# A change to a kernel

A Trainium2 kernel in raw Bass. Each change is traced through the code before it is run; then its result is given, and at the end why.

## The inputs

From the reference program:

~~~python
kernel_name = 'mk_gnn_preln_d2_gnn_r64_4d50fd'
~~~

The reference program's inputs, by name, type and shape:

~~~text
x: float32 [100000, 128]
src: int32 [150000]
dst: int32 [150000]
edge_attr_16: float32 [3300000, 16]
L0_gnn_Wl1: float32 [128, 128]
L0_gnn_bl1: float32 [128]
L0_gnn_Wr1: float32 [128, 128]
L0_gnn_Wl2: float32 [128, 128]
L0_gnn_bl2: float32 [128]
L0_gnn_Wr2: float32 [128, 128]
L0_gnn_Wl3: float32 [128, 128]
L0_gnn_bl3: float32 [128]
L0_gnn_Wr3: float32 [128, 128]
L1_gnn_W1: float32 [128, 128]
L1_gnn_b1: float32 [128]
L1_gnn_W2: float32 [128, 128]
L1_gnn_b2: float32 [128]
L1_gnn_W3: float32 [128, 128]
L1_gnn_b3: float32 [128]
~~~

## The kernel

This version passes the check below. Parts that the changes do not touch are left out, as marked.

~~~python
from contextlib import ExitStack
import numpy as np
import concourse.bass as bass
from concourse import mybir
F32 = mybir.dt.float32
F16 = mybir.dt.float16
BF16 = mybir.dt.bfloat16
I32 = mybir.dt.int32
ALU = mybir.AluOpType
ACT = mybir.ActivationFunctionType
AX = mybir.AxisListType
P = 128
N = 100000
D = 128
E = 150000
RPP = 4
BLOCK = P * RPP
BLOCKS = -(-N // BLOCK)
NPAD = BLOCKS * BLOCK
TAIL = (N - (BLOCKS - 1) * BLOCK) // RPP
UN = 4
TURNS = BLOCKS // UN
GROUPS = 3
GSTART = [0, 171, 342, BLOCK]
GW = [GSTART[j + 1] - GSTART[j] for j in range(GROUPS)]
TILES = BLOCKS * GROUPS
GB = -(-TILES // P)
ROW = 300
ROWS = E // ROW
CAP = P - 1
COLS = BLOCKS * RPP
HALF = COLS // 2
KEY0 = 8500000.0
NOKEY = -16000000.0
OOB = 200000
CHP, CHW = 125, E // 125
ET = -(-E // P)
EPS = 1e-5
HT = 12
HTURNS = TILES // HT
GT = 4
assert BLOCKS % UN == 0 and TILES % HT == 0 and ET % GT == 0 and E % ROW == 0
C_IOTA, C_ID, C_LO, C_W, C_GS, C_LOWER = 0, COLS, COLS + P, COLS + P + GB, COLS + P + 2 * GB, COLS + P + 2 * GB + 3
C_ALL = C_LOWER + P
def shape_constants():
    c = np.zeros((P, C_ALL), np.float32)
    c[:, C_IOTA:C_IOTA + COLS] = np.arange(COLS)
    c[:, C_ID:C_ID + P] = np.eye(P)
    g = np.arange(GB)[None, :] * P + np.arange(P)[:, None]
    c[:, C_LO:C_LO + GB] = BLOCK * (g // GROUPS) + np.array(GSTART)[g % GROUPS]
    c[:, C_W:C_W + GB] = np.where(g < TILES, np.array(GW)[g % GROUPS], 0)
    c[:, C_GS:C_GS + GROUPS] = GSTART[:GROUPS]
    c[:, C_LOWER:C_LOWER + P] = np.tril(np.ones((P, P)), -1)
    return c
NORM, SAGE1, SAGE2, SAGE3, GCN1, GCN2, GCN3 = range(7)
LAYERS = [SAGE1, SAGE2, SAGE3, GCN1, GCN2, GCN3]
SAGES = [SAGE1, SAGE2, SAGE3]
STAGES = {
# ... lines 59 to 80 left out
}
def done(stage, phase, turn):
    unit, phases = STAGES[stage]
    return (turn + ((1 if stage == "gathered" else 2) + TURNS * list(phases).index(phase))) * unit
def before(stage, phase, turn):
    unit, phases = STAGES[stage]
    ahead = len([p for p in phases if p < phase])
    return (turn + ((0 if stage == "gathered" else 1) + TURNS * ahead)) * unit
def build(nc, x, src, dst, consts, sage_w, sage_b, gcn_w, gcn_b, out):
    h_a = nc.dram_tensor("h_a", [NPAD, D], F32, kind="Internal").ap()
    h_b = nc.dram_tensor("h_b", [NPAD, D], F32, kind="Internal").ap()
    residual = nc.dram_tensor("residual", [NPAD, D], F32, kind="Internal").ap()
    agg = nc.dram_tensor("agg", [NPAD, D], F32, kind="Internal").ap()
    H_IN = {SAGE1: h_a, SAGE2: h_b, SAGE3: h_a, GCN1: h_b, GCN2: h_a, GCN3: h_b}
    H_OUT = {NORM: h_a, SAGE1: h_b, SAGE2: h_a, SAGE3: h_b, GCN1: h_a, GCN2: h_b}
    def rows(array, block):
        v = array.rearrange("(s p i) d -> s p (i d)", p=P, i=RPP)
        return v[bass.ds(block, 1)].rearrange("s p f -> (s p) f")
    def tail_rows(array):
        return array[(BLOCKS - 1) * BLOCK:N, :].rearrange("(p i) d -> p (i d)", i=RPP)
    with ExitStack() as ctx:
        def sb(name, shape, dt=F32):
            return ctx.enter_context(nc.sbuf_tensor(name, shape, dt))
        def sem(name):
            return ctx.enter_context(nc.semaphore(name))
        bank = [ctx.enter_context(nc.psum_tensor(f"bank{k}", [P, 512], F32)) for k in range(8)]
# ... lines 107 to 110 left out
        iota16 = sb("iota16", [P, COLS], F16)
# ... lines 112 to 126 left out
        deg_in = sb("deg_in", [P, COLS])
        deg_out = sb("deg_out", [P, COLS])
        flag = sb("flag", [1, 1], I32)
        def four(name, shape, dt=F32):
            return [sb(f"{name}{k}", shape, dt) for k in range(UN)]
# ... lines 132 to 141 left out
        mv = four("mv", [P, RPP, 2])
        std = four("std", [P, RPP])
        scale = four("scale", [P, RPP])
        shift = four("shift", [P, RPP])
        s = {name: [sem(f"{name}{k}") for k in range(UN)] for name in STAGES}
        s_cst, s_w, s_edges, s_first = sem("s_cst"), sem("s_w"), sem("s_edges"), sem("s_first")
        s_clear, s_firstb, s_rows, s_win = sem("s_clear"), sem("s_firstb"), sem("s_rows"), sem("s_win")
        s_chk, s_chksum, s_flag, s_ready = sem("s_chk"), sem("s_chksum"), sem("s_flag"), sem("s_ready")
        s_top, s_slots = sem("s_top"), sem("s_slots")
        s_keys, s_keys_t = sem("s_keys"), sem("s_keys_t")
        s_oh = [sem(f"s_oh{k}") for k in range(4)]
        s_oh_used = [sem(f"s_oh_used{k}") for k in range(4)]
        s_h4, s_h4_out = sem("s_h4"), sem("s_h4_out")
        s_hist, s_sq, s_sqrt, s_tables = sem("s_hist"), sem("s_sq"), sem("s_sqrt"), sem("s_tables")
        s_dve, s_passed = sem("s_dve"), {e: sem(f"s_passed_{e}") for e in ("sp", "pool", "dve")}
        s_gload, s_zero, s_stage, s_eq = sem("s_gload"), sem("s_zero"), sem("s_stage"), sem("s_eq")
        s_spread, s_tot, s_new = sem("s_spread"), sem("s_tot"), sem("s_new")
        s_gath = [sem(f"s_gath{n}") for n in range(len(LAYERS))]
        s_scat = [sem(f"s_scat{n}") for n in range(len(LAYERS))]
        PREP_W = GB * ROW * 2
        win_dst = sb("win_dst", [P, GB, 2 * ROW + 1], I32)
        win_src = sb("win_src", [P, GB, 2 * ROW], I32)
        wa = sb("wa", [P, PREP_W])
        wb = sb("wb", [P, PREP_W])
        keys = sb("keys", [P, PREP_W])
# ... lines 167 to 171 left out
        oh_p = [sb(f"oh_p{k}", [P, P], F16) for k in range(4)]
        oh_c = [sb(f"oh_c{k}", [P, COLS], F16) for k in range(4)]
        oh_q = [sb(f"oh_q{k}", [P, P], F16) for k in range(4)]
        oh_d = [part[k][:, 0:HALF].bitcast(F16) for k in range(4)]
        oh_r = sb("oh_r", [P, TILES, RPP], F16)
# ... lines 177 to 196 left out
        src_p, src_c, dst_p = [keys[:, (k + 1) * GB * P:(k + 1) * GB * P + TILES] for k in range(3)]
        dst_c = ku[3][:, 0:TILES]
        top8 = sb("top8", [P, GB, 8])
        block = ctx.enter_context(nc.Block())
        def for_blocks(eng, stages, phase):
            most = max(a for a, _ in stages)
            for k in range(most):
                for a, stage in stages:
                    if k >= most - a:
                        n = k - (most - a)
                        stage(n // UN, n % UN, n, False)
            def turn(t, last):
                for k in range(UN):
                    for a, stage in stages:
                        up, slot = divmod(k + a, UN)
                        if last and t + up >= TURNS:
                            continue
                        stage(t + up, slot, t * UN + (k + a), last and t + up == TURNS - 1 and slot == UN - 1)
            peeled = 1 if most <= UN else 2
            with eng.Fori(0, TURNS - peeled) as t:
                turn(t, False)
            for t in range(TURNS - peeled, TURNS):
                turn(t, True)
# ... lines 220 to 235 left out
        def credit(eng, names):
            for name in names:
                for k in range(UN):
                    eng.sem_inc(s[name][k], STAGES[name][0])
        @block.sync
        def _(sp):
# ... lines 242 to 257 left out
            def phase(ph, general):
                if ph != NORM:
                    for k in range(UN):
                        sp.wait_ge(s["stored"][k], before("stored", ph, 0))
                if ph == GCN3:
                    for k in range(UN):
                        sp.wait_ge(s["res_stored"][k], done("res_stored", SAGE3, TURNS - 1))
                if ph != NORM and general:
                    sp.wait_ge(s_scat[LAYERS.index(ph)], 16 * ET)
                def load(t, k, b, last):
                    if ph == NORM:
                        sp.wait_ge(s["out_ready"][k], before("out_ready", ph, t))
                        if last:
                            sp.dma_start(x_rows[k][0:TAIL, :], tail_rows(x)).then_inc(s["x_loaded"][k], 16)
                        else:
                            sp.dma_start(x_rows[k][:, :], rows_x(b)).then_inc(s["x_loaded"][k], 16)
                        return
                    sp.wait_ge(s["summed"][k], before("summed", ph, t))
                    sp.dma_start(x_rows[k][:, :], rows(H_IN[ph], b)).then_inc(s["x_loaded"][k], 16)
                    if general:
                        sp.dma_start(onehot[k][:, :], rows(agg, b)).then_inc(s["agg_loaded"][k], 16)
                def load_residual(t, k, b, last):
                    if ph == SAGE3:
                        sp.wait_ge(s["res_stored"][k], before("res_stored", ph, t))
                        passed(sp, "sp")
                        sp.wait_ge(s["out_ready"][k], before("out_ready", ph, t))
                        passed(sp, "sp")
                        if last:
                            sp.dma_start(res_rows[k][0:TAIL, :], tail_rows(x)).then_inc(s["res_loaded"][k], 16)
                        else:
                            sp.dma_start(res_rows[k][:, :], rows_x(b)).then_inc(s["res_loaded"][k], 16)
                    if ph == GCN3:
                        sp.wait_ge(s["combined"][k], before("combined", ph, t))
                        sp.dma_start(res_rows[k][:, :], rows(residual, b)).then_inc(s["res_loaded"][k], 16)
                def store(t, k, b, last):
                    if ph == SAGE3:
                        sp.wait_ge(s["res_added"][k], done("res_added", ph, t))
                        sp.dma_start(rows(residual, b), res_rows[k][:, :]).then_inc(s["res_stored"][k], 16)
                    sp.wait_ge(s["out_ready"][k], done("out_ready", ph, t))
                    if ph != GCN3:
                        sp.dma_start(rows(H_OUT[ph], b), result[k][:, :]).then_inc(s["stored"][k], 16)
                    elif last:
                        sp.dma_start(tail_rows(out), result[k][0:TAIL, :]).then_inc(s["stored"][k], 16)
                    else:
                        sp.dma_start(rows_out(b), result[k][:, :]).then_inc(s["stored"][k], 16)
                if ph == NORM:
                    stages = [(3, load), (0, store)]
                elif ph in (SAGE3, GCN3):
                    stages = [(5, load), (3, load_residual), (0, store)]
                else:
                    stages = [(5, load), (0, store)]
                for_blocks(sp, stages, ph)
            def whole_blocks(array):
                return array[0:(BLOCKS - 1) * BLOCK, :]
            def rows_x(b):
                return rows(whole_blocks(x), b)
            def rows_out(b):
                return rows(whole_blocks(out), b)
            phase(NORM, False)
            def fast():
                for ph in LAYERS:
                    phase(ph, False)
                for k in range(UN):
                    sp.wait_ge(s["stored"][k], done("stored", GCN3, TURNS - 1))
            def general():
                sp.wait_ge(s_clear, 2)
                for a, g in ((src, g_src), (dst, g_dst)):
                    sp.dma_start(g[0:P - 1, :], a[0:(P - 1) * ET].rearrange("(p w) -> p w", p=P - 1)).then_inc(s_gload, 16)
                    sp.dma_start(g[P - 1:P, 0:E - (P - 1) * ET], a[(P - 1) * ET:E].rearrange("(p w) -> p w", p=1)).then_inc(s_gload, 16)
                for ph in LAYERS:
                    for k in range(UN):
                        sp.wait_ge(s["stored"][k], before("stored", ph, 0))
                    sp.wait_ge(s_clear, 3 + LAYERS.index(ph))
                    with sp.Fori(0, BLOCKS) as b:
                        sp.dma_start(rows(agg, b), onehot[0][:, :]).then_inc(s_zero, 16)
                        sp.wait_ge(s_zero, (b + (1 + BLOCKS * LAYERS.index(ph))) * 16)
                        passed(sp, "sp")
                    phase(ph, True)
                for k in range(UN):
                    sp.wait_ge(s["stored"][k], done("stored", GCN3, TURNS - 1))
            if_slots(sp, fast, general)
        @block.gpsimd
        def _(pool):
            pool.wait_ge(s_rows, 1)
            for g in range(GB):
                for half in range(2):
                    at = bass.IndirectOffsetOnAxis(ap=row_idx[:, 2 * g + half:2 * g + half + 1], axis=0)
                    for array, win in ((dst, win_dst), (src, win_src)):
                        pool.indirect_dma_start(win[:, g, half * ROW:(half + 1) * ROW], None,
                                                array.rearrange("(r w) -> r w", w=ROW), at,
                                                bounds_check=ROWS - 1, oob_is_err=False).then_inc(s_win, 16)
            def fast():
                for ph in LAYERS:
                    for k in range(UN):
                        pool.wait_ge(s["stored"][k], before("stored", ph, 0))
                    def gather(t, k, b, last):
                        pool.wait_ge(s["idx_staged"][k], done("idx_staged", ph, t))
                        passed(pool, "pool")
                        pool.wait_ge(s["summed"][k], before("summed", ph, t))
                        passed(pool, "pool")
                        for j in range(GROUPS):
                            pool.indirect_dma_start(slot_rows[k][:, j, :], None, H_IN[ph][:, :],
                                                    bass.IndirectOffsetOnAxis(ap=idx[k][:, j:j + 1], axis=0),
                                                    bounds_check=N - 1, oob_is_err=False).then_inc(s["gathered"][k], 16)
                    for_blocks(pool, [(0, gather)], ph)
            def general():
                for ph in LAYERS:
                    n = LAYERS.index(ph)
                    pool.wait_ge(s_zero, 16 * BLOCKS * (n + 1))
                    with pool.Fori(0, ET) as e:
                        pool.wait_ge(s_stage, e + (1 + n * ET))
                        passed(pool, "pool")
                        pool.indirect_dma_start(slot_rows[0][:, 0, :], None, H_IN[ph][:, :],
                                                bass.IndirectOffsetOnAxis(ap=idx[0][:, 0:1], axis=0),
                                                bounds_check=N - 1, oob_is_err=False).then_inc(s_gath[n], 16)
                        pool.indirect_dma_start(slot_rows[0][:, 1, :], None, agg[:, :],
                                                bass.IndirectOffsetOnAxis(ap=idx[0][:, 1:2], axis=0),
                                                bounds_check=N - 1, oob_is_err=False).then_inc(s_gath[n], 16)
                        pool.wait_ge(s_new, e + (1 + n * ET))
                        passed(pool, "pool")
                        pool.indirect_dma_start(agg[:, :], bass.IndirectOffsetOnAxis(ap=idx[1][:, 0:1], axis=0),
                                                slot_rows[1][:, 0, :], None,
                                                bounds_check=N - 1, oob_is_err=False).then_inc(s_scat[n], 16)
            if_slots(pool, fast, general)
        @block.scalar
        def _(act):
            credit(act, ["idx_staged", "xt_out", "prod_out", "std", "out_ready"])
            def phase(ph, general):
                def stage_idx(t, k, b, last):
                    if not (ph == SAGE1 and isinstance(t, int) and t == 0):
                        act.wait_ge(s["gathered"][k], before("gathered", ph, t))
                    act.copy(idx[k][:, :], slot_src[:, bass.ds(b * GROUPS, GROUPS)]).then_inc(s["idx_staged"][k], 1)
                def rows_out_t(t, k, b, last):
                    act.wait_ge(s["summed"][k], done("summed", ph, t))
                    act.wait_ge(s["dense"][k], before("dense", ph, t))
                    act.copy(xt_sb[k][:, :], x_t[k % 2][:, :]).then_inc(s["xt_out"][k], 1)
                def prod_out(t, k, b, last):
                    act.wait_ge(s["dense"][k], done("dense", ph, t))
                    if ph == SAGE3:
                        act.wait_ge(s["res_added"][k], before("res_added", ph, t))
                    for i in range(RPP):
                        at = slice(i * D, (i + 1) * D)
                        last_op = act.activation(part[k][:, at], prod[k % 2][:, at], ACT.Copy,
                                                 scale=inv_deg[:, bass.ds(b * RPP + i, 1)])
                    last_op.then_inc(s["prod_out"][k], 1)
                def deviation(t, k, b, last):
                    act.wait_ge(s["stats"][k], done("stats", ph, t))
                    act.wait_ge(s["rstd"][k], before("rstd", ph, t))
                    act.activation(std[k][:, :], mv[k][:, :, 1], ACT.Sqrt, bias=eps[:, 0:1]).then_inc(s["std"][k], 1)
                def finish(t, k, b, last):
                    act.wait_ge(s["stored"][k], before("stored", ph, t))
                    if ph in (NORM, SAGE3):
                        act.wait_ge(s["rstd"][k], done("rstd", ph, t))
                        rows_in = x_rows if ph == NORM else res_rows
                        for i in range(RPP):
                            at = slice(i * D, (i + 1) * D)
                            last_op = act.activation(result[k][:, at], rows_in[k][:, at], ACT.Relu,
                                                     bias=shift[k][:, i:i + 1], scale=scale[k][:, i:i + 1])
                        last_op.then_inc(s["out_ready"][k], 1)
                    elif ph in SAGES:
                        act.wait_ge(s["combined"][k], done("combined", ph, t))
                        act.activation(result[k][:, :], part[k][:, :], ACT.Relu).then_inc(s["out_ready"][k], 1)
                    else:
                        act.wait_ge(s["combined"][k], done("combined", ph, t))
                        for i in range(RPP):
                            at = slice(i * D, (i + 1) * D)
                            last_op = act.activation(result[k][:, at], part[k][:, at], ACT.Relu,
                                                     scale=norm_src[:, bass.ds(b * RPP + i, 1)])
                        last_op.then_inc(s["out_ready"][k], 1)
                if ph == NORM:
                    act.wait_ge(s_ready, 1)
                    for_blocks(act, [(1, deviation), (0, finish)], ph)
                    return
                if ph == SAGE3:
                    stages = [(7, stage_idx), (3, rows_out_t), (2, prod_out), (1, deviation), (0, finish)]
                elif ph in SAGES:
                    stages = [(6, stage_idx), (2, rows_out_t), (1, prod_out), (0, finish)]
                elif ph != GCN3:
                    stages = [(6, stage_idx), (2, rows_out_t), (0, finish)]
                else:
                    stages = [(6, stage_idx), (2, rows_out_t)]
                if general:
                    stages = stages[1:]
                for_blocks(act, stages, ph)
            phase(NORM, False)
            def roots():
                act.wait_ge(s_sq, 1)
                act.activation(norm_dst[:, :], deg_in[:, :], ACT.Sqrt).then_inc(s_sqrt, 1)
                act.activation(norm_src[:, :], deg_out[:, :], ACT.Sqrt).then_inc(s_sqrt, 1)
                act.wait_ge(s_tables, 1)
            def fast():
                roots()
                for ph in LAYERS:
                    phase(ph, False)
            def general():
                roots()
                for ph in LAYERS:
                    phase(ph, True)
            if_slots(act, fast, general)
        @block.vector
        def _(dve):
            credit(dve, ["onehot", "sum_out", "combined", "res_added", "moments", "stats", "inverse", "scaled", "rstd"])
            dve.sem_inc(s_h4_out, 1)
            count = [0]
            def start(ins):
                count[0] += 1
                ins.then_inc(s_dve, 1)
            def settle():
                dve.wait_ge(s_dve, count[0])
            def step(ins):
                start(ins)
                settle()
            def begin():
                start(dve.memset(eps[:, :], EPS))
                dve.memset(wb[:, 0:CHW].bitcast(I32), OOB).then_inc(s_clear, 1)
# ... lines 473 to 495 left out
            def check_edges():
                dve.wait_ge(s_edges, 64)
                step(dve.tensor_tensor(e_tmp, e_dst, e_next, ALU.is_gt))
                step(dve.tensor_reduce(check3[0:CHP, 0:1], e_tmp, AX.X, ALU.add))
                step(dve.tensor_tensor(e_tmp, e_dst, e_next, ALU.not_equal))
                step(dve.tensor_tensor(e_tmp2, e_dst, e_src, ALU.is_equal))
                step(dve.tensor_tensor_reduce(e_tmp, e_tmp, e_tmp2, 1.0, 0.0, ALU.mult, ALU.add, check3[0:CHP, 1:2]))
            def make_keys():
                dve.wait_ge(s_win, 16 * 4 * GB)
                lo = cst[:, C_LO:C_LO + GB].unsqueeze(2).to_broadcast([P, GB, 2 * ROW])
                width = cst[:, C_W:C_W + GB].unsqueeze(2).to_broadcast([P, GB, 2 * ROW])
                w_dst, w_next, w_src = win_dst[:, :, 0:2 * ROW], win_dst[:, :, 1:2 * ROW + 1], win_src[:, :, :]
                kept, loop, key = w3(wa), w3(wb), w3(keys)
                step(dve.tensor_tensor(kept, w_dst, w_next, ALU.not_equal))
                step(dve.tensor_tensor(loop, w_dst, w_src, ALU.is_equal))
                step(dve.tensor_tensor(loop, kept, loop, ALU.mult))
                step(dve.tensor_tensor(key, w_dst, lo, ALU.subtract))
                step(dve.tensor_tensor(kept, key, width, ALU.is_lt))
                step(dve.scalar_tensor_tensor(kept, key, 0.0, kept, ALU.is_ge, ALU.mult))
                step(dve.tensor_tensor(kept, kept, loop, ALU.is_gt))
                step(dve.tensor_reduce(small[:, 0:GB], kept, AX.X, ALU.add))
                step(dve.tensor_scalar(small[:, GB:2 * GB], small[:, 0:GB], float(CAP), None, ALU.is_gt))
                dve.tensor_reduce(check3[:, 2:3], small[:, GB:2 * GB], AX.X, ALU.add).then_inc(s_chk, 1)
                step(dve.tensor_scalar(key, key, float(N), KEY0, ALU.mult, ALU.subtract))
                step(dve.tensor_tensor(key, key, w_src, ALU.add))
                step(dve.tensor_tensor(key, key, kept, ALU.mult))
                step(dve.tensor_scalar(kept, kept, 1.0, -NOKEY, ALU.subtract, ALU.mult))
                step(dve.tensor_tensor(key, key, kept, ALU.add))
                dve.wait_ge(s_chksum, 1)
                step(dve.tensor_copy(counts3[:, 0:3], bank[1][0:1, 0:3]))
                step(dve.tensor_scalar(counts3[:, 4:5], counts3[:, 1:2], float(N), None, ALU.is_equal))
                step(dve.tensor_tensor(counts3[:, 3:4], counts3[:, 0:1], counts3[:, 2:3], ALU.add))
                step(dve.tensor_scalar(counts3[:, 5:6], counts3[:, 3:4], 0.0, None, ALU.is_equal))
                dve.tensor_tensor(flag[:, :], counts3[:, 4:5], counts3[:, 5:6], ALU.mult).then_inc(s_flag, 1)
            def cut_biases():
                dve.wait_ge(s_w, 16 * 15)
                for r in range(3):
                    at = slice(32 * r, 32 * r + 1)
                    four_times = b_parts[at, :, :].rearrange("r l (i d) -> r l i d", i=RPP)
                    for i in range(RPP):
                        start(dve.tensor_copy(four_times[:, :, i, :], b_row[at, :, :]))
                    if r < 2:
                        step(dve.tensor_copy(b_cut[:, :, :], b_row[:, :, :]))
                        step(dve.tensor_tensor(b_row[:, :, :], b_row[:, :, :], b_cut[:, :, :], ALU.subtract))
            def pick_slots():
                key = w3(keys)
                dve.sem_inc(s_top, 2 * GB + 1)
                with dve.Fori(0, P // 8) as r:
# ... lines 544 to 549 left out
                    for g in range(GB):
                        dve.match_replace(key[:, g, :], top8[:, g, :], key[:, g, :], NOKEY).then_inc(s_top, 1)
                    dve.tensor_copy(top[:, :, bass.ds(r * 8, 8)], top8[:, :, :]).then_inc(s_top, 1)
                dve.wait_ge(s_top, (P // 8 + 1) * (2 * GB + 1))
                dve.sem_inc(s_keys, 1)
# ... lines 555 to 568 left out
                step(dve.scalar_tensor_tensor(rest, fix, -float(N), rest, ALU.mult, ALU.add))
                step(dve.tensor_scalar(gone, place, 0.0, None, ALU.is_lt))
                start(dve.scalar_tensor_tensor(slot_place[:, :], gone, -2000.0, place, ALU.mult, ALU.add))
                step(dve.scalar_tensor_tensor(rest, gone, float(OOB), rest, ALU.mult, ALU.add))
                dve.tensor_copy(slot_src[:, :], rest).then_inc(s_slots, 1)
                dve.wait_ge(s_slots, 1)
            def table_places(number_p, number_c, number, t1, t2):
                start(dve.tensor_scalar(t1, number, 2, P - 1, ALU.logical_shift_right, ALU.bitwise_and))
                step(dve.tensor_scalar(t2, number, 9, 2, ALU.logical_shift_right, ALU.logical_shift_left))
                step(dve.tensor_copy(number_p, t1))
                step(dve.tensor_scalar(t1, number, RPP - 1, None, ALU.bitwise_and))
                step(dve.tensor_tensor(number_c, t2, t1, ALU.add))
            def count_slots():
                t1, t2 = kt[0].bitcast(I32)[:, 0:TILES], kt[1].bitcast(I32)[:, 0:TILES]
                table_places(src_p, src_c, slot_src[:, 0:TILES], t1, t2)
                by_group = slot_place[:, 0:TILES].rearrange("p (b j) -> p b j", j=GROUPS)
                start_of = cst[:, C_GS:C_GS + GROUPS].unsqueeze(1).to_broadcast([P, BLOCKS, GROUPS])
                step(dve.tensor_tensor(kt[2][:, 0:TILES].rearrange("p (b j) -> p b j", j=GROUPS), by_group, start_of, ALU.add))
                step(dve.tensor_copy(t1, kt[2][:, 0:TILES]))
                start(dve.tensor_scalar(t2, t1, 2, None, ALU.arith_shift_right))
                step(dve.tensor_scalar(t1, t1, RPP - 1, None, ALU.bitwise_and))
                start(dve.tensor_copy(dst_p, t2))
                step(dve.tensor_copy(dst_c, t1))
                step(dve.tensor_tensor(oh_r[:, :, :], dst_c.unsqueeze(2).to_broadcast([P, TILES, RPP]),
                                       iota[:, 0:RPP].unsqueeze(1).to_broadcast([P, TILES, RPP]), ALU.is_equal))
                with dve.Fori(0, HTURNS) as h:
                    for u in range(HT):
                        k, n = u % 4, u // 4
                        dve.wait_ge(s_oh_used[k], h * (HT // 4) + (n + 1))
                        dve.tensor_scalar(oh_q[k][:, :], iota16[:, 0:P], dst_p[:, bass.ds(h * HT + u, 1)], None, ALU.is_equal)
                        dve.tensor_scalar(oh_p[k][:, :], iota16[:, 0:P], src_p[:, bass.ds(h * HT + u, 1)], None, ALU.is_equal)
                        dve.tensor_scalar(oh_c[k][:, :], iota16[:, :], src_c[:, bass.ds(h * HT + u, 1)], None, ALU.is_equal)\
                           .then_inc(s_oh[k], 1)
                    dve.wait_ge(s_h4, h + 1)
                    dve.tensor_copy(deg_in[:, bass.ds(h * 4 * RPP, 4 * RPP)], bank[4][:, 0:4 * RPP]).then_inc(s_h4_out, 1)
                dve.wait_ge(s_h4_out, HTURNS + 1)
                dve.wait_ge(s_hist, 1)
                start(dve.tensor_scalar(deg_in[:, :], deg_in[:, :], 1.0, None, ALU.add))
                start(dve.tensor_scalar(deg_out[:, 0:HALF], bank[6][:, 0:HALF], 1.0, None, ALU.add))
                step(dve.tensor_scalar(deg_out[:, HALF:COLS], bank[7][:, 0:HALF], 1.0, None, ALU.add))
            def count_edges():
                dve.memset(wa[:, 0:2 * ET].bitcast(I32), OOB).then_inc(s_clear, 1)
                dve.wait_ge(s_gload, 64)
                table_places(g_sp, g_sc, g_src, g_t1, g_t2)
                table_places(g_dp, g_dc, g_dst, g_t1, g_t2)
                step(dve.tensor_copy(g_dstf, g_dst))
                with dve.Fori(0, ET // GT) as h:
                    for k in range(GT):
                        dve.wait_ge(s_oh_used[k], h + 1)
                        dve.tensor_scalar(oh_p[k][:, :], iota16[:, 0:P], g_sp[:, bass.ds(h * GT + k, 1)], None, ALU.is_equal)
                        dve.tensor_scalar(oh_c[k][:, :], iota16[:, :], g_sc[:, bass.ds(h * GT + k, 1)], None, ALU.is_equal)
                        dve.tensor_scalar(oh_q[k][:, :], iota16[:, 0:P], g_dp[:, bass.ds(h * GT + k, 1)], None, ALU.is_equal)
                        dve.tensor_scalar(oh_d[k], iota16[:, :], g_dc[:, bass.ds(h * GT + k, 1)], None, ALU.is_equal)\
                           .then_inc(s_oh[k], 1)
                dve.wait_ge(s_hist, 1)
                for c in range(2):
                    at = slice(c * HALF, (c + 1) * HALF)
                    start(dve.tensor_scalar(deg_in[:, at], bank[4 + c][:, 0:HALF], 1.0, None, ALU.max))
                    step(dve.tensor_scalar(deg_out[:, at], bank[6 + c][:, 0:HALF], 1.0, None, ALU.max))
            def norms():
                dve.sem_inc(s_sq, 1)
                step(dve.reciprocal(inv_deg[:, :], deg_in[:, :]))
                dve.wait_ge(s_sqrt, 2)
                dve.reciprocal(norm_dst[:, :], norm_dst[:, :]).then_inc(s_tables, 1)
                dve.reciprocal(norm_src[:, :], norm_src[:, :]).then_inc(s_tables, 1)
                dve.wait_ge(s_tables, 2)
            def add_messages(ph):
# ... lines 636 to 642 left out
                with dve.Fori(0, ET) as e:
                    dve.tensor_copy(idx[0][:, 0:1], g_src[:, bass.ds(e, 1)]).then_inc(s_dve, 1)
                    dve.tensor_copy(idx[0][:, 1:2], g_dst[:, bass.ds(e, 1)]).then_inc(s_dve, 1)
                    dve.wait_ge(s_dve, e * per + (base + 2))
                    dve.tensor_scalar(sum_t[0][:, 0:P], ones[:, :], g_dstf[:, bass.ds(e, 1)], None, ALU.mult).then_inc(s_stage, 1)
                    dve.wait_ge(s_spread, e + (n * ET + 1))
                    dve.tensor_scalar(sum_t[1][:, 0:P], bank[4][:, 0:P], g_dstf[:, bass.ds(e, 1)], None, ALU.is_equal).then_inc(s_dve, 1)
                    dve.wait_ge(s_dve, e * per + (base + 3))
                    dve.tensor_tensor_reduce(sum_t[2][:, 0:P], sum_t[1][:, 0:P], cst[:, C_LOWER:C_LOWER + P], 1.0, 0.0,
                                             ALU.mult, ALU.add, small[:, 0:1]).then_inc(s_eq, 1)
                    dve.wait_ge(s_eq, e + (n * ET + 1))
                    dve.tensor_scalar(small[:, 1:2], small[:, 0:1], 0.0, float(OOB), ALU.is_gt, ALU.mult).then_inc(s_dve, 1)
                    dve.wait_ge(s_dve, e * per + (base + 4))
                    dve.tensor_tensor(small[:, 2:3], small[:, 1:2], g_dstf[:, bass.ds(e, 1)], ALU.add).then_inc(s_dve, 1)
                    dve.wait_ge(s_dve, e * per + (base + 5))
                    dve.tensor_copy(idx[1][:, 0:1], small[:, 2:3]).then_inc(s_dve, 1)
# ... lines 659 to 664 left out
            def phase(ph, general):
# ... lines 666 to 686 left out
                def combine(t, k, b, last):
# ... lines 688 to 697 left out
                    for i in range(RPP):
                        at = slice(i * D, (i + 1) * D)
                        other = res_rows[k][:, at] if ph == GCN3 else b_g[l][:, :]
                        last_op = dve.scalar_tensor_tensor(part[k][:, at], prod[k % 2][:, at],
                                                           norm_dst[:, bass.ds(b * RPP + i, 1)], other, ALU.mult, ALU.add)
                    last_op.then_inc(s["combined"][k], 1)
                def add_residual(t, k, b, last):
                    dve.wait_ge(s["combined"][k], done("combined", ph, t))
                    dve.wait_ge(s["res_loaded"][k], done("res_loaded", ph, t))
                    dve.tensor_tensor(res_rows[k][:, :], res_rows[k][:, :], part[k][:, :], ALU.add).then_inc(s["res_added"][k], 1)
                def add_bias(t, k, b, last):
                    dve.wait_ge(s["combined"][k], done("combined", ph, t))
                    dve.wait_ge(s["stored"][k], before("stored", ph, t))
                    dve.tensor_tensor(result[k][:, :].rearrange("p (i d) -> p i d", i=RPP),
                                      part[k][:, :].rearrange("p (i d) -> p i d", i=RPP),
                                      b_g[l][:, :].unsqueeze(1).to_broadcast([P, RPP, D]), ALU.add).then_inc(s["out_ready"][k], 1)
                def statistics(t, k, b, last):
                    if ph == NORM:
                        dve.wait_ge(s["x_loaded"][k], done("x_loaded", ph, t))
# ... lines 717 to 721 left out
                    for i in range(RPP):
                        last_op = dve.bn_stats(bn6[k][:, i, :], rows_in[k][:, i * D:(i + 1) * D])
                    last_op.then_inc(s["moments"][k], 1)
                def aggregate(t, k, b, last):
                    dve.wait_ge(s["moments"][k], done("moments", ph, t))
                    passed(dve, "dve")
                    for i in range(RPP):
                        last_op = dve.bn_aggr(mv[k][:, i, :], bn6[k][:, i, :])
                    last_op.then_inc(s["stats"][k], 1)
                def invert(t, k, b, last):
                    dve.wait_ge(s["std"][k], done("std", ph, t))
                    dve.wait_ge(s["out_ready"][k], before("out_ready", ph, t))
                    dve.reciprocal(scale[k][:, :], std[k][:, :]).then_inc(s["inverse"][k], 1)
                def scale_out(t, k, b, last):
                    dve.wait_ge(s["inverse"][k], done("inverse", ph, t))
                    dve.tensor_tensor(scale[k][:, :], scale[k][:, :], norm_src[:, bass.ds(b * RPP, RPP)], ALU.mult)\
                       .then_inc(s["scaled"][k], 1)
                def find_shift(t, k, b, last):
                    scaled = "scaled" if ph == SAGE3 else "inverse"
                    dve.wait_ge(s[scaled][k], done(scaled, ph, t))
                    dve.scalar_tensor_tensor(shift[k][:, :], mv[k][:, :, 0], -1.0, scale[k][:, :], ALU.mult, ALU.mult)\
                       .then_inc(s["rstd"][k], 1)
                if ph == NORM:
                    stages = [(2, statistics), (0, invert), (2, aggregate), (0, find_shift)]
                elif ph == SAGE3:
                    stages = [(2, sums_out), (0, aggregate), (1, combine), (4, first_onehot), (0, invert), (1, add_residual),
                              (0, scale_out), (4, other_onehots), (0, find_shift), (1, statistics)]
                else:
                    stages = [(2, first_onehot), (2, other_onehots), (1, sums_out), (0, combine)]
                    if ph == GCN3:
                        stages.append((0, add_bias))
                for_blocks(dve, [x for x in stages if not (general and x[1] in (first_onehot, other_onehots))], ph)
            begin()
            check_edges()
            make_keys()
            cut_biases()
            phase(NORM, False)
            steps_before = count[0]
            def fast():
                pick_slots()
                count_slots()
                norms()
                for ph in LAYERS:
                    phase(ph, False)
            def general():
                count[0] = steps_before
                count_edges()
                norms()
                for ph in LAYERS:
                    add_messages(ph)
                    phase(ph, True)
            if_slots(dve, fast, general)
        @block.tensor
        def _(pe):
            credit(pe, ["summed", "dense"])
            for k in range(4):
                pe.sem_inc(s_oh_used[k], 1)
            pe.wait_ge(s_ready, 1)
            pe.matmul(bank[0][:, 0:ROWS], ones[0:1, :], first_f[:, :], start=True, stop=True).then_inc(s_firstb, 1)
            pe.wait_ge(s_chk, 1)
            pe.matmul(bank[1][0:1, 0:3], ones[:, 0:1], check3[:, 0:3], start=True, stop=True).then_inc(s_chksum, 1)
            def open_counts(banks, stop=False):
                for c in banks:
                    last_op = pe.matmul(bank[c][:, 0:HALF], zero16[0:1, 0:P], zero16[0:1, 0:HALF], start=not stop, stop=stop,
                                        skip_group_check=True)
                return last_op
            def count_slots():
                pe.wait_ge(s_keys, 1)
                for g in range(GB):
                    last_op = pe.transpose(bank[2 + g // 4][:, (g % 4) * P:(g % 4 + 1) * P], top[:, g, :], ident)
                last_op.then_inc(s_keys_t, 1)
                open_counts((6, 7))
                with pe.Fori(0, HTURNS) as h:
                    pe.wait_ge(s_h4_out, h + 1)
                    for u in range(HT):
                        k, n = u % 4, u // 4
                        pe.wait_ge(s_oh[k], h * (HT // 4) + (n + 1))
                        first, last = u % GROUPS == 0, u % GROUPS == GROUPS - 1
                        at = (u // GROUPS) * RPP
                        q = pe.matmul(bank[4][:, at:at + RPP], oh_q[k][:, :],
                                      oh_r[:, bass.ds(h * HT + u, 1), :].rearrange("p t r -> p (t r)"),
                                      start=first, stop=last, skip_group_check=True)
                        for c in range(2):
                            o = pe.matmul(bank[6 + c][:, 0:HALF], oh_p[k][:, :], oh_c[k][:, c * HALF:(c + 1) * HALF],
                                          start=False, stop=False, skip_group_check=True)
                        o.then_inc(s_oh_used[k], 1)
                    q.then_inc(s_h4, 1)
                open_counts((6, 7), True).then_inc(s_hist, 1)
            def count_edges():
                open_counts((4, 5, 6, 7))
                with pe.Fori(0, ET // GT) as h:
                    for k in range(GT):
                        pe.wait_ge(s_oh[k], h + 1)
                        for c in range(2):
                            at = slice(c * HALF, (c + 1) * HALF)
                            pe.matmul(bank[6 + c][:, 0:HALF], oh_p[k][:, :], oh_c[k][:, at], start=False, stop=False, skip_group_check=True)
                            o = pe.matmul(bank[4 + c][:, 0:HALF], oh_q[k][:, :], oh_d[k][:, at], start=False, stop=False, skip_group_check=True)
                        o.then_inc(s_oh_used[k], 1)
                open_counts((4, 5, 6, 7), True).then_inc(s_hist, 1)
            def add_messages(ph):
                n = LAYERS.index(ph)
                with pe.Fori(0, ET) as e:
                    pe.wait_ge(s_stage, e + (n * ET + 1))
                    pe.matmul(bank[4][:, 0:P], sum_t[0][:, 0:P], ident, start=True, stop=True).then_inc(s_spread, 1)
                    pe.wait_ge(s_eq, e + (n * ET + 1))
                    pe.wait_ge(s_gath[n], (e + 1) * 32)
                    pe.matmul(bank[5][:, 0:D], sum_t[1][:, 0:P], slot_rows[0][:, 0, :], start=True, stop=True).then_inc(s_tot, 1)
            def phase(ph, general):
                l = LAYERS.index(ph) % 3
                def front(t, k, b, last):
                    x_k, s_k = x_t[k % 2], slot_sum[k % 2]
                    pe.wait_ge(s["x_loaded"][k], done("x_loaded", ph, t))
                    wait_bank_free(pe, "sum_out", ph, t, k)
                    wait_bank_free(pe, "xt_out", ph, t, k)
                    for i in range(RPP):
                        at = slice(i * P, (i + 1) * P)
                        pe.transpose(x_k[:, at], x_rows[k][:, at], ident)
                    if general:
                        pe.wait_ge(s["agg_loaded"][k], done("agg_loaded", ph, t))
                        for i in range(RPP):
                            at = slice(i * P, (i + 1) * P)
                            last_op = pe.transpose(s_k[:, at], onehot[k][:, at], ident)
                    else:
                        pe.wait_ge(s["onehot"][k], done("onehot", ph, t))
                        pe.wait_ge(s["gathered"][k], done("gathered", ph, t))
                        for j in range(GROUPS):
                            at = slice(GSTART[j], GSTART[j + 1])
                            last_op = pe.matmul(s_k[:, at], slot_rows[k][:, j, :], onehot[k][:, at], start=True, stop=True)
                    last_op.then_inc(s["summed"][k], 1)
                def dense(t, k, b, last):
                    pe.wait_ge(s["sum_out"][k], done("sum_out", ph, t))
                    wait_bank_free(pe, "combined", ph, t, k)
                    w = w_l[l] if ph in SAGES else w_g[l]
                    for i in range(RPP):
                        at = slice(i * P, (i + 1) * P)
                        last_op = pe.matmul(prod[k % 2][:, at], sum_t[k][:, at], w[:, :], start=True, stop=True)
                    if ph in SAGES:
                        pe.wait_ge(s["xt_out"][k], done("xt_out", ph, t))
                        pe.matmul(prod_x[k % 2][:, :], ones16[:, :], b_parts[:, l, :], start=True, stop=False,
                                  skip_group_check=True)
                        for i in range(RPP):
                            at = slice(i * P, (i + 1) * P)
                            last_op = pe.matmul(prod_x[k % 2][:, at], xt_sb[k][:, at], w_r[l][:, :], start=False, stop=True,
                                                skip_group_check=True)
                    last_op.then_inc(s["dense"][k], 1)
                for_blocks(pe, [(1, front), (0, dense)], ph)
            def fast():
                count_slots()
                pe.wait_ge(s_tables, 2)
                for ph in LAYERS:
                    phase(ph, False)
            def general():
                count_edges()
                pe.wait_ge(s_tables, 2)
                for ph in LAYERS:
                    add_messages(ph)
                    phase(ph, True)
            if_slots(pe, fast, general)
_WEIGHTS = ["L0_gnn_Wl1", "L0_gnn_Wr1", "L0_gnn_Wl2", "L0_gnn_Wr2", "L0_gnn_Wl3", "L0_gnn_Wr3",
            "L1_gnn_W1", "L1_gnn_W2", "L1_gnn_W3"]
_BIASES = ["L0_gnn_bl1", "L0_gnn_bl2", "L0_gnn_bl3", "L1_gnn_b1", "L1_gnn_b2", "L1_gnn_b3"]
def make_program(nc):
    def given(name, shape, dt=F32):
        return nc.dram_tensor(name, shape, dt, kind="ExternalInput").ap()
# ... lines 886 to 889 left out
    out = nc.dram_tensor("out", [N, D], F32, kind="ExternalOutput").ap()
# ... lines 891 to 901 left out
~~~

## The check

Each version is built for the chip and then run in the instruction-level simulator with its race detector on. The run must end, and the outputs must be finite and agree with the reference within bounds. A version can fail by a data race, a semaphore race, a deadlock, NaN or inf, wrong values, a read of memory that it has not written, or a refusal by the build. The simulator fills memory that was never written with NaN and refuses most reads of bytes that still belong to an earlier tile. The race detector takes semaphore waits and drains, with what follows from them, as order. Queue order serves between TensorE's matmuls and transposes, except in the row-tile case below; on another engine it does not order a compute instruction's write after an earlier compute instruction's read, whatever the distance. It also counts as data races, when nothing orders them, two engines on one PSUM bank and 32-partition quadrant, reads included; two matmuls from different row tiles of one tiling mode into one bank and quadrant; and two Pool instructions in which different Q7 cores both read or both write the same 16 partitions, the cores being counted from each operand's start partition. A wait on an engine's compute instruction covers its earlier compute instructions. Most reads of SBUF or PSUM bytes last written under another tensor's name are refused, padding included.

## Change 1, to the kernel above

~~~diff
--- before.py
+++ after.py
@@ -36,10 +36,8 @@
 CHP, CHW = 125, E // 125
 ET = -(-E // P)
 EPS = 1e-5
-HT = 12
-HTURNS = TILES // HT
 GT = 4
-assert BLOCKS % UN == 0 and TILES % HT == 0 and ET % GT == 0 and E % ROW == 0
+assert BLOCKS % UN == 0 and UN * GROUPS % 4 == 0 and ET % GT == 0 and E % ROW == 0
 C_IOTA, C_ID, C_LO, C_W, C_GS, C_LOWER = 0, COLS, COLS + P, COLS + P + GB, COLS + P + 2 * GB, COLS + P + 2 * GB + 3
 C_ALL = C_LOWER + P
 def shape_constants():
@@ -151,7 +149,7 @@
         s_keys, s_keys_t = sem("s_keys"), sem("s_keys_t")
         s_oh = [sem(f"s_oh{k}") for k in range(4)]
         s_oh_used = [sem(f"s_oh_used{k}") for k in range(4)]
-        s_h4, s_h4_out = sem("s_h4"), sem("s_h4_out")
+        s_degree, s_degree_out = sem("s_degree"), sem("s_degree_out")
         s_hist, s_sq, s_sqrt, s_tables = sem("s_hist"), sem("s_sq"), sem("s_sqrt"), sem("s_tables")
         s_dve, s_passed = sem("s_dve"), {e: sem(f"s_passed_{e}") for e in ("sp", "pool", "dve")}
         s_gload, s_zero, s_stage, s_eq = sem("s_gload"), sem("s_zero"), sem("s_stage"), sem("s_eq")
@@ -313,13 +311,13 @@
                 return rows(whole_blocks(x), b)
             def rows_out(b):
                 return rows(whole_blocks(out), b)
-            phase(NORM, False)
             def fast():
-                for ph in LAYERS:
+                for ph in [NORM] + LAYERS:
                     phase(ph, False)
                 for k in range(UN):
                     sp.wait_ge(s["stored"][k], done("stored", GCN3, TURNS - 1))
             def general():
+                phase(NORM, True)
                 sp.wait_ge(s_clear, 2)
                 for a, g in ((src, g_src), (dst, g_dst)):
                     sp.dma_start(g[0:P - 1, :], a[0:(P - 1) * ET].rearrange("(p w) -> p w", p=P - 1)).then_inc(s_gload, 16)
@@ -439,17 +437,18 @@
                 if general:
                     stages = stages[1:]
                 for_blocks(act, stages, ph)
-            phase(NORM, False)
             def roots():
                 act.wait_ge(s_sq, 1)
                 act.activation(norm_dst[:, :], deg_in[:, :], ACT.Sqrt).then_inc(s_sqrt, 1)
                 act.activation(norm_src[:, :], deg_out[:, :], ACT.Sqrt).then_inc(s_sqrt, 1)
                 act.wait_ge(s_tables, 1)
             def fast():
+                phase(NORM, False)
                 roots()
                 for ph in LAYERS:
                     phase(ph, False)
             def general():
+                phase(NORM, True)
                 roots()
                 for ph in LAYERS:
                     phase(ph, True)
@@ -457,7 +456,7 @@
         @block.vector
         def _(dve):
             credit(dve, ["onehot", "sum_out", "combined", "res_added", "moments", "stats", "inverse", "scaled", "rstd"])
-            dve.sem_inc(s_h4_out, 1)
+            dve.sem_inc(s_degree_out, UN)
             count = [0]
             def start(ins):
                 count[0] += 1
@@ -578,7 +577,7 @@
                 step(dve.tensor_copy(number_p, t1))
                 step(dve.tensor_scalar(t1, number, RPP - 1, None, ALU.bitwise_and))
                 step(dve.tensor_tensor(number_c, t2, t1, ALU.add))
-            def count_slots():
+            def place_slots():
                 t1, t2 = kt[0].bitcast(I32)[:, 0:TILES], kt[1].bitcast(I32)[:, 0:TILES]
                 table_places(src_p, src_c, slot_src[:, 0:TILES], t1, t2)
                 by_group = slot_place[:, 0:TILES].rearrange("p (b j) -> p b j", j=GROUPS)
@@ -591,17 +590,21 @@
                 step(dve.tensor_copy(dst_c, t1))
                 step(dve.tensor_tensor(oh_r[:, :, :], dst_c.unsqueeze(2).to_broadcast([P, TILES, RPP]),
                                        iota[:, 0:RPP].unsqueeze(1).to_broadcast([P, TILES, RPP]), ALU.is_equal))
-                with dve.Fori(0, HTURNS) as h:
-                    for u in range(HT):
-                        k, n = u % 4, u // 4
-                        dve.wait_ge(s_oh_used[k], h * (HT // 4) + (n + 1))
-                        dve.tensor_scalar(oh_q[k][:, :], iota16[:, 0:P], dst_p[:, bass.ds(h * HT + u, 1)], None, ALU.is_equal)
-                        dve.tensor_scalar(oh_p[k][:, :], iota16[:, 0:P], src_p[:, bass.ds(h * HT + u, 1)], None, ALU.is_equal)
-                        dve.tensor_scalar(oh_c[k][:, :], iota16[:, :], src_c[:, bass.ds(h * HT + u, 1)], None, ALU.is_equal)\
-                           .then_inc(s_oh[k], 1)
-                    dve.wait_ge(s_h4, h + 1)
-                    dve.tensor_copy(deg_in[:, bass.ds(h * 4 * RPP, 4 * RPP)], bank[4][:, 0:4 * RPP]).then_inc(s_h4_out, 1)
-                dve.wait_ge(s_h4_out, HTURNS + 1)
+            def count_tile(j):
+                def stage(t, k, b, last):
+                    u = GROUPS * k + j
+                    o = u % 4
+                    dve.wait_ge(s_oh_used[o], t * GROUPS + (u // 4 + 1))
+                    dve.tensor_scalar(oh_q[o][:, :], iota16[:, 0:P], dst_p[:, bass.ds(b * GROUPS + j, 1)], None, ALU.is_equal)
+                    dve.tensor_scalar(oh_p[o][:, :], iota16[:, 0:P], src_p[:, bass.ds(b * GROUPS + j, 1)], None, ALU.is_equal)
+                    dve.tensor_scalar(oh_c[o][:, :], iota16[:, :], src_c[:, bass.ds(b * GROUPS + j, 1)], None, ALU.is_equal)\
+                       .then_inc(s_oh[o], 1)
+                return stage
+            def in_degrees_out(t, k, b, last):
+                dve.wait_ge(s_degree, t * UN + (k + 1))
+                dve.tensor_copy(deg_in[:, bass.ds(b * RPP, RPP)], bank[4][:, k * RPP:(k + 1) * RPP]).then_inc(s_degree_out, 1)
+            def finish_counts():
+                dve.wait_ge(s_degree_out, BLOCKS + UN)
                 dve.wait_ge(s_hist, 1)
                 start(dve.tensor_scalar(deg_in[:, :], deg_in[:, :], 1.0, None, ALU.add))
                 start(dve.tensor_scalar(deg_out[:, 0:HALF], bank[6][:, 0:HALF], 1.0, None, ALU.add))
@@ -741,8 +744,11 @@
                     dve.wait_ge(s[scaled][k], done(scaled, ph, t))
                     dve.scalar_tensor_tensor(shift[k][:, :], mv[k][:, :, 0], -1.0, scale[k][:, :], ALU.mult, ALU.mult)\
                        .then_inc(s["rstd"][k], 1)
-                if ph == NORM:
+                if ph == NORM and general:
                     stages = [(2, statistics), (0, invert), (2, aggregate), (0, find_shift)]
+                elif ph == NORM:
+                    stages = [(2, statistics), (1, count_tile(0)), (0, invert), (2, aggregate), (1, count_tile(1)),
+                              (0, find_shift), (0, in_degrees_out), (1, count_tile(2))]
                 elif ph == SAGE3:
                     stages = [(2, sums_out), (0, aggregate), (1, combine), (4, first_onehot), (0, invert), (1, add_residual),
                               (0, scale_out), (4, other_onehots), (0, find_shift), (1, statistics)]
@@ -755,16 +761,18 @@
             check_edges()
             make_keys()
             cut_biases()
-            phase(NORM, False)
             steps_before = count[0]
             def fast():
                 pick_slots()
-                count_slots()
+                place_slots()
+                phase(NORM, False)
+                finish_counts()
                 norms()
                 for ph in LAYERS:
                     phase(ph, False)
             def general():
                 count[0] = steps_before
+                phase(NORM, True)
                 count_edges()
                 norms()
                 for ph in LAYERS:
@@ -791,21 +799,22 @@
                     last_op = pe.transpose(bank[2 + g // 4][:, (g % 4) * P:(g % 4 + 1) * P], top[:, g, :], ident)
                 last_op.then_inc(s_keys_t, 1)
                 open_counts((6, 7))
-                with pe.Fori(0, HTURNS) as h:
-                    pe.wait_ge(s_h4_out, h + 1)
-                    for u in range(HT):
-                        k, n = u % 4, u // 4
-                        pe.wait_ge(s_oh[k], h * (HT // 4) + (n + 1))
-                        first, last = u % GROUPS == 0, u % GROUPS == GROUPS - 1
-                        at = (u // GROUPS) * RPP
-                        q = pe.matmul(bank[4][:, at:at + RPP], oh_q[k][:, :],
-                                      oh_r[:, bass.ds(h * HT + u, 1), :].rearrange("p t r -> p (t r)"),
-                                      start=first, stop=last, skip_group_check=True)
-                        for c in range(2):
-                            o = pe.matmul(bank[6 + c][:, 0:HALF], oh_p[k][:, :], oh_c[k][:, c * HALF:(c + 1) * HALF],
-                                          start=False, stop=False, skip_group_check=True)
-                        o.then_inc(s_oh_used[k], 1)
-                    q.then_inc(s_h4, 1)
+                with pe.Fori(0, TURNS) as t:
+                    for k in range(UN):
+                        pe.wait_ge(s_degree_out, t * UN + (k + 1))
+                        for j in range(GROUPS):
+                            u = GROUPS * k + j
+                            o = u % 4
+                            pe.wait_ge(s_oh[o], t * GROUPS + (u // 4 + 1))
+                            q = pe.matmul(bank[4][:, k * RPP:(k + 1) * RPP], oh_q[o][:, :],
+                                          oh_r[:, bass.ds(t * (UN * GROUPS) + u, 1), :].rearrange("p t r -> p (t r)"),
+                                          start=j == 0, stop=j == GROUPS - 1, skip_group_check=True)
+                            if j == GROUPS - 1:
+                                q.then_inc(s_degree, 1)
+                            for c in range(2):
+                                last_op = pe.matmul(bank[6 + c][:, 0:HALF], oh_p[o][:, :], oh_c[o][:, c * HALF:(c + 1) * HALF],
+                                                    start=False, stop=False, skip_group_check=True)
+                            last_op.then_inc(s_oh_used[o], 1)
                 open_counts((6, 7), True).then_inc(s_hist, 1)
             def count_edges():
                 open_counts((4, 5, 6, 7))
~~~

### Trace

1. The hunks in order.
- Constants: `HT`, `HTURNS` go; the assert gains `UN * GROUPS % 4 == 0`.
- Semaphores: `s_h4`, `s_h4_out` become `s_degree`, `s_degree_out`.
- Sync: `phase(NORM, ...)` moves inside `fast` and `general`.
- Scalar: the same move, ahead of `roots()`.
- Vector: the credit becomes `sem_inc(s_degree_out, UN)`.
- Vector: `count_slots` splits into `place_slots`, the stages `count_tile(j)` (`oh_q`, `oh_p`, `oh_c`, `s_oh`, `s_oh_used`) and `in_degrees_out` (`bank[4]` to `deg_in`), and `finish_counts`.
- Vector: the fast NORM stage list takes those stages; NORM now follows `pick_slots` and `place_slots`.
- Tensor: the loop runs over `TURNS` and `k`, with a wait on `s_degree_out` and an increment of `s_degree` per block; banks 4, 6, 7.

2. Numbers. BLOCK = 512, BLOCKS = 196, TURNS = 49, TILES = 588, COLS = 784, HALF = 392. `UN * GROUPS % 4` is 12 % 4 = 0, so the assert holds. The printed code keeps no use of `HT` or `HTURNS`.

3. Left out: `if_slots`, parts of `begin`, `pick_slots`, `phase`, `statistics`, and the definitions of `kt`, `ku`, `top`; the forecast rests on printed lines only.

4. Order on VectorE in `for_blocks`. `most` = 2. The prologue issues `statistics` and `aggregate` for blocks 0 and 1, and `count_tile(0..2)` for block 0. The step for block b then issues, in list order: `statistics(b+2)`, tile (b+1, 0), `invert(b)`, `aggregate(b+2)`, tile (b+1, 1), `find_shift(b)`, `in_degrees_out(b)`, tile (b+1, 2). With g = 3·block + j, tiles are issued in rising g. In the last turn, stages whose `t + up >= TURNS` are skipped, so the last tile is 587 and the last copy is block 195.

5. Do the one-hot buffer counts match? Since a turn holds 12 tiles, o = g % 4 and the use number of buffer o is `t * GROUPS + u // 4 + 1` = g // 4 + 1. Tile 0 waits `s_oh_used[0] >= 1`, met by the credit `pe.sem_inc(s_oh_used[k], 1)`. Tile 4 waits for 2, which needs the last matmul of tile 0. Tile 587 (t = 48, u = 11, o = 3) waits for 147, that is credit plus 146 earlier uses. TensorE waits `s_oh[o]` for the same number with no credit. The `oh_q` matmul precedes the one that carries `s_oh_used`, and a wait on an engine's compute instruction covers its earlier compute instructions. The buffers are safely handed over.

6. Can the two engines block each other? VectorE at `in_degrees_out(b)` needs `s_degree >= b + 1`, raised by the `oh_q` matmul of tile 3b+2, issued in step b−1. Tile g needs TensorE to finish tile g−4: tile 3b+3 needs 3b−1, tile 3b+4 needs 3b, tile 3b+5 needs 3b+1. TensorE at block b waits `s_degree_out >= b + 1`; with the credit of 4 this needs b−3 copies, blocks 0 to b−4, issued four steps earlier. `finish_counts` waits for 200 = 4 + 196, reached. No cycle forms.

7. Columns of `bank[4]`. Block b uses columns 4(b % 4) to 4(b % 4)+3. TensorE rewrites them for block b+4 only after `s_degree_out >= b + 5`, which is the credit plus copies 0 to b. The same bytes are therefore ordered. The values also hold: `start=j == 0` clears the bank's bits but not its data, and each group of three matmuls closes before the next opens.

8. Is the bank itself used by two engines at once? The Trainium skill, "PSUM — Partial Sum Buffer", states that two engines on one bank and quadrant collide even at disjoint columns, and that guards must go by bank and quadrant, not by address. Both `bank[4][:, k * RPP:(k + 1) * RPP]` operands cover all 128 partitions. The removed code kept the engines apart: TensorE began turn h only after `s_h4_out >= h + 1`, the copy of turn h−1, and the copy waited on `s_h4`, raised after the last `bank[4]` matmul of the turn.

9. The first trip in the new code. VectorE reads `bank[4][:, 0:4]` in `in_degrees_out(0)` after `s_degree >= 1`, which orders it after tile 2's matmul only. TensorE goes on to block 1: `pe.wait_ge(s_degree_out, 2)` is met by the credit of 4 without any copy. Tile 3 waits `s_oh[3] >= 1`, raised by `count_tile(0)` for block 1, which VectorE issued before the copy. Tile 4 waits `s_oh[0] >= 2`, also raised before the copy. So the matmuls into `bank[4][:, 4:8]` for tiles 3 and 4 follow nothing that follows the copy.

10. Is the copy ordered after those matmuls instead? Before the copy, VectorE has waited on `s_oh_used[3] >= 1` (credit), `s_oh_used[0] >= 2` (tile 0) and `s_degree >= 1` (tile 2). The waits in `invert` and `find_shift` lead to ScalarE, Sync and VectorE, none of which has waited on tiles 3 or 4. Only tile 5, whose `s_oh[1]` increment comes after the copy, is ordered. The VectorE read of bank 4 and two TensorE writes to bank 4, same quadrants, are unordered. The same pair recurs at every block: for b = 100 the wait for block 101 needs only copies 0 to 97, and for b = 194 the wait for block 195 needs copies 0 to 191.

11. The semaphores. The four-count credit on `s_degree_out` is issued at the top of the VectorE program and all later increments come from that engine. `s_degree` has a single incrementing engine. Each matmul carries at most one increment: `q` takes `s_degree`, `last_op` takes `s_oh_used`. Nothing here precedes the finding of step 10.

12. The moved NORM phase. On Sync, the `s["stored"]`, `s_scat` and `agg` branches are all guarded by `ph != NORM` or follow the NORM `return`, so `general` alters nothing. On ScalarE the NORM branch returns before `stages[1:]`. NORM now overlaps the counting; `src_p` and `dst_p` lie in `keys`, and `dst_c` is last read in `place_slots` under `step`. `src_p` is written under `step`, and `dst_p` under `start` followed by a `step`. `count` is static through the new stages, which do not call `start`. Whether `ku` or `kt` alias a NORM buffer is in left-out lines.

13. Banks 6 and 7 are read only after `s_hist >= 1`, raised by the closing `open_counts`. In the fast branch the next printed TensorE work follows `s_tables >= 2`, which comes after `finish_counts`.

14. Weighing. Counts, indices and values hold and no deadlock appears. The fault found is the lost exclusion on `bank[4]`: from block 0 onward, `in_degrees_out` reads the bank while nothing orders the matmuls of the next block against it, on every schedule. This depends on the fast branch running, which `flag` selects for sorted edges in which the last edge of each of the N nodes is its self loop; the general branch has no such pair. The forecast is a PSUM bank conflict reported as a data race at the first copy.

Verdict before the run: it fails with a data race (chance of passing: 6 in 100).

### Result

The version failed with a data race.

~~~text
PsumBankConflict: PSUM bank conflict (core 0): DVE READ(bank4) and the earlier PE WRITE(bank4) both use PSUM bank 4, partitions 0-31, and nothing orders them: the earlier instruction is PE instruction #19 and engine DVE is only synchronized with PE instructions through #16.
Prior Instruction I-10435 :  PE Matmult out=[dt.float32@bank4_set+4:[[512, 128], [1, 4]]] in=[dt.float16@oh_r_set:R[PE_tmp_10433][[2352, 128], [1, 4]], dt.float16@oh_q3_set:[[128, 128], [1, 128]]] start_tensor_calc=True stop_tensor_calc=False tile_size=(128, 128) tile_position=(0, 0) 
Current Instruction I-6495 : DVE TensorCopy out=[dt.float32@deg_in_set:R[DVE_tmp_6500][[784, 128], [1, 4]]] in=[dt.float32@bank4_set:[[512, 128], [1, 4]]]  update:S[s_degree_out]++1
~~~

## Trying a fix

Steps 9 and 10 found it: PE #19 writes `bank4_set+4` from `oh_q3`, tile 3, while DVE, synchronized through #16, reads `bank4_set` in `in_degrees_out(0)`. Each block's first matmul must wait for the preceding copy; reducing the `UN` credit to 1 supplies that order.

~~~diff
--- before.py
+++ after.py
@@ -457,5 +457,5 @@
         def _(dve):
             credit(dve, ["onehot", "sum_out", "combined", "res_added", "moments", "stats", "inverse", "scaled", "rstd"])
-            dve.sem_inc(s_degree_out, UN)
+            dve.sem_inc(s_degree_out, 1)
             count = [0]
             def start(ins):
@@ -605,5 +605,5 @@
                 dve.tensor_copy(deg_in[:, bass.ds(b * RPP, RPP)], bank[4][:, k * RPP:(k + 1) * RPP]).then_inc(s_degree_out, 1)
             def finish_counts():
-                dve.wait_ge(s_degree_out, BLOCKS + UN)
+                dve.wait_ge(s_degree_out, BLOCKS + 1)
                 dve.wait_ge(s_hist, 1)
                 start(dve.tensor_scalar(deg_in[:, :], deg_in[:, :], 1.0, None, ALU.add))
~~~

TensorE's wait at block b now counts the credit and copies 0 to b−1, so no later matmul meets copy b in bank 4. The final wait becomes 197. Copy b needs tile 3b+2, issued before it, while tiles 3b+3 to 3b+5 need at most tile 3b+1, so no cycle forms. The remaining risk is a second fault in buffers whose definitions are left out, now that NORM overlaps the counting; it seems small. Chance of passing: 88 in 100.

The patched version passed the check.

The run confirms that a credit of 1 cures the fault; the patched version was not run on a chip. "Each block's first matmul must wait for the preceding copy" is false: block 0 has none, and alternating two banks with a credit of 2 would also serve. The patch gives up TensorE's lead: a block's matmuls, those into banks 6 and 7 included, now wait for the preceding block's copy. The NORM overlap stays.

## Why change 1 failed

The rule is in the Trainium skill, "PSUM — Partial Sum Buffer": two engines on one bank and quadrant collide even at disjoint columns. Before the change, `s_h4` and `s_h4_out`, with a credit of 1, alternated the engines by whole turns. A chip would be harmed whenever the two accesses overlap: that page reports a collision error and mostly wrong reads (not run on a chip).

The trace in hindsight. Steps 9 and 10 decided it, applying the bank rule of step 8. Step 10 is false in "The same pair recurs at every block": block 195 has no successor, so the pair occurs at blocks 0 to 194, 195 copies of 196. Step 14's "which `flag` selects" rested on the left-out `if_slots`; the message settles that the fast branch ran, since only it has this copy. Its condition is also incomplete: in `make_keys`, `flag` further needs the sum of `check3[:, 2:3]` to be zero, so no tile may keep more than `CAP` edges. Step 14 is false, too, in "nothing orders the matmuls of the next block against it": the third of them into bank 4 follows the copy, as step 10 says. Since step 14 needed `if_slots`, step 3 is false in "the forecast rests on printed lines only". Step 12's doubt about `ku` and `kt` also rested on left-out lines; the patched version keeps `place_slots` before NORM and passed, so no race arose there on the simulator.

To carry over. When a change deepens a PSUM handover between two of TensorE, ScalarE and VectorE, for example by raising a semaphore credit, check whether the slots lie in different PSUM banks or quadrants. A credit of several slots over column ranges of one bank orders the bytes but lets both engines onto the same bank and quadrant.
